# A change to a kernel

A Trainium2 kernel in Tile for eight cores. Each change is traced through the code before it is run; then its result is given, and at the end why.

## The inputs

From the reference program:

~~~python
kernel_name = 'mk_prb_d2_jaxref_r8_db9777'
~~~

The reference program's inputs, by name, type and shape, before any split over the cores:

~~~text
L0_attn_x: bfloat16 [8, 512, 128]
L0_attn_W1q: bfloat16 [128, 128]
L0_attn_b1q: bfloat16 [128]
L0_attn_W2q: bfloat16 [128, 128]
L0_attn_b2q: bfloat16 [128]
L0_attn_W1k: bfloat16 [128, 128]
L0_attn_b1k: bfloat16 [128]
L0_attn_W2k: bfloat16 [128, 128]
L0_attn_b2k: bfloat16 [128]
L0_attn_W1v: bfloat16 [128, 128]
L0_attn_b1v: bfloat16 [128]
L0_attn_W2v: bfloat16 [128, 128]
L0_attn_b2v: bfloat16 [128]
L0_attn_ln_w: bfloat16 [128]
L0_attn_ln_b: bfloat16 [128]
L0_ffn_w_gate: bfloat16 [352, 128]
L0_ffn_w_up: bfloat16 [352, 128]
L0_ffn_w_down: bfloat16 [128, 352]
L1_attn_Wq: bfloat16 [128, 1024]
L1_attn_bq: bfloat16 [1024]
L1_attn_Wk: bfloat16 [128, 64]
L1_attn_bk: bfloat16 [64]
L1_attn_Wv: bfloat16 [128, 64]
L1_attn_bv: bfloat16 [64]
L1_attn_Wo: bfloat16 [1024, 128]
L1_attn_bo: bfloat16 [128]
L1_ffn_Wg: bfloat16 [128, 8]
L1_ffn_bg: bfloat16 [8]
L1_ffn_W1: bfloat16 [8, 128, 512]
L1_ffn_b1: bfloat16 [8, 512]
L1_ffn_W2: bfloat16 [8, 512, 128]
L1_ffn_b2: bfloat16 [8, 128]
~~~

## The kernel

This version passes the check below. Lines that stand in the diff are not repeated here, as marked.

~~~python
from concourse import mybir
import concourse.bass as bass
dt = mybir.dt
F32 = dt.float32
BF = dt.bfloat16
# ... lines 6 to 11 stand in the diff
    every = ("core_a", "core_b", "hbm")
    return {
        "L0_attn_x": (every, None, None),
        "L0_ffn_w_gate": (every, None),
        "L0_ffn_w_up": (every, None),
        "L0_ffn_w_down": (every, None),
    }
def tok4(ap, b):
# ... lines 20 to 49 stand in the diff
    ve = pool.tile([128, n], F32, name="ve", tag=tag + "ve")
    rs = pool.tile([128, n], F32, name="rs", tag=tag + "rs")
    nm = pool.tile([128, n], F32, name="nm", tag=tag + "nm")
    for k in range(n):
        nc.vector.bn_stats(st[:, k, :], src(k))
        nc.vector.bn_aggr(mv[:, k, :], st[:, k, :])
    nc.vector.tensor_scalar(ve[:], mv[:, :, 1], eps, None, A.add)
    nc.gpsimd.tensor_tensor(rs[:], ve[:], mhalf[:, 0:n], A.pow)
    return mv, rs, nm
def neg_mean(nc, mv, rs, nm):
    nc.vector.scalar_tensor_tensor(nm[:], mv[:, :, 0], -1.0, rs[:], A.mult, A.mult)
def kernel(tc, ins, outs):
    nc = tc.nc
# ... lines 63 to 71 stand in the diff
        nc.sync.dma_start(out=x_sb[:], in_=ins["L0_attn_x"][0].rearrange("(b p) c -> p b c", p=128))
        wraw = wp.tile([88, 192], BF, name="wraw")
        nc.scalar.dma_start(out=wraw[0:44, 0:128], in_=ins["L0_ffn_w_gate"][:, :])
        nc.scalar.dma_start(out=wraw[44:88, 0:128], in_=ins["L0_ffn_w_up"][:, :])
        nc.scalar.dma_start(out=wraw[:, 128:192], in_=ins["L0_ffn_w_down"][:, :].flatten().rearrange("(p e) -> p e", e=64))
        w0 = {}
        for nm in ["W1q", "W1k", "W1v", "W2q", "W2k", "W2v"]:
            w0[nm] = wp.tile([128, 128], BF, name=nm)
        for nm in ["W1q", "W1k", "W1v"]:
            nc.sync.dma_start(out=w0[nm][:], in_=ins["L0_attn_" + nm][:, :])
        rows = wp.tile([16, 128], BF, name="rows")
        for i, nm in enumerate(["b1q", "b1k", "b1v", "b2q", "b2k"]):
            nc.sync.dma_start(out=rows[i:i + 1, :], in_=ins["L0_attn_" + nm][:].unsqueeze(0))
        for nm in ["W2q", "W2k", "W2v"]:
            nc.sync.dma_start(out=w0[nm][:], in_=ins["L0_attn_" + nm][:, :])
        nc.sync.dma_start(out=rows[5:13, :], in_=ins["L1_attn_bq"][:].rearrange("(j f) -> j f", f=128))
        nc.sync.dma_start(out=rows[13:14, 0:64], in_=ins["L1_attn_bk"][:].unsqueeze(0))
        nc.sync.dma_start(out=rows[13:14, 64:128], in_=ins["L1_attn_bk"][:].unsqueeze(0))
        NR = 14
        b2v_r = wp.tile([1, 128], BF, name="b2v_r")
        nc.sync.dma_start(out=b2v_r[:], in_=ins["L0_attn_b2v"][:].unsqueeze(0))
        lnw = wp.tile([128, 128], BF, name="lnw")
        nc.sync.dma_start(out=lnw[:], in_=ins["L0_attn_ln_w"][:].unsqueeze(0).to_broadcast([128, 128]))
        lnb = wp.tile([1, 128], BF, name="lnb")
        nc.sync.dma_start(out=lnb[:], in_=ins["L0_attn_ln_b"][:].unsqueeze(0))
        wk2 = wp.tile([128, 128], BF, name="wk2")
        nc.sync.dma_start(out=wk2[:, 0:64], in_=ins["L1_attn_Wk"][:, :])
        nc.sync.dma_start(out=wk2[:, 64:128], in_=ins["L1_attn_Wk"][:, :])
        wq = wp.tile([128, 1024], BF, name="wq")
        nc.sync.dma_start(out=wq[:], in_=ins["L1_attn_Wq"][:, :])
        wv = wp.tile([128, 64], BF, name="wv")
        nc.sync.dma_start(out=wv[:], in_=ins["L1_attn_Wv"][:, :])
        bv_r = wp.tile([1, 64], BF, name="bv_r")
        nc.sync.dma_start(out=bv_r[:], in_=ins["L1_attn_bv"][:].unsqueeze(0))
        wgt = wp.tile([128, 8], BF, name="wgt")
        nc.sync.dma_start(out=wgt[:], in_=ins["L1_ffn_Wg"][:, :])
        bg_r = wp.tile([1, 8], BF, name="bg_r")
        nc.sync.dma_start(out=bg_r[:], in_=ins["L1_ffn_bg"][:].unsqueeze(0))
        b2o = wp.tile([8, 128], BF, name="b2o")
        nc.sync.dma_start(out=b2o[:], in_=ins["L1_ffn_b2"][:, :])
        bo_r = wp.tile([1, 128], BF, name="bo_r")
        nc.sync.dma_start(out=bo_r[:], in_=ins["L1_attn_bo"][:].unsqueeze(0))
        b1r = wp.tile([8, 512], BF, name="b1r")
        nc.sync.dma_start(out=b1r[:], in_=ins["L1_ffn_b1"][:, :])
        mhalf = wp.tile([128, 4], F32, name="mhalf")
        V.memset(mhalf[:], -0.5)
        ones1 = wp.tile([1, 128], BF, name="ones1")
        V.memset(ones1[:], 1.0)
        onesc = wp.tile([128, 1], BF, name="onesc")
        V.memset(onesc[:], 1.0)
        cmean = wp.tile([128, 128], BF, name="cmean")
        V.memset(cmean[:], -0.125 / 256.0)
# ... lines 124 to 129 stand in the diff
        G.memset(ident[:], 0.0)
        G.affine_select(out=ident[:], in_=ident[:], compare_op=A.not_equal, fill=1.0, base=0, pattern=[[-1, 128]], channel_multiplier=1)
        identf = wp.tile([128, 128], F32, name="identf")
# ... lines 133 to 159 stand in the diff
            s1, s2 = cc.sems
            i1 = cc.remote_dma_broadcast_einops(gu_all[:], gu_my[:], remote_sem=s1, repeat="R p f -> S p R f")
# ... lines 162 to 169 stand in the diff
        for t in (wo[0:1, 0, 0:1], w1[0:1, 0, 0:1], w2[0:1, 0, 0, 0:1]):
            G.tensor_copy(t, gu_all[0:1, 0, 0:1])
# ... lines 172 to 192 stand in the diff
            ps = bank("qk0_ps")
            T.matmul(ps[:], lhsT=w0["W2" + n][:], rhs=hT[n][:], start=True, stop=True)
            qk0[n] = sb.tile([128, 512], BF, name="qk0" + n)
            S.activation(qk0[n][:], ps[:], AF.Identity, bias=cols[:, 3 + i:4 + i])
        qT0, kT0 = qk0["q"], qk0["k"]
        vps = bank("v0_ps")
        for b in range(4):
            T.matmul(vps[:, b * 128:(b + 1) * 128], lhsT=hT["v"][:, b * 128:(b + 1) * 128], rhs=w0["W2v"][:], start=True, stop=False)
# ... lines 201 to 216 stand in the diff
            n = 512 - 128 * jb
            T.matmul(ps[:, 0:n], lhsT=kT0[:, jb * 128:(jb + 1) * 128], rhs=qT0[:, jb * 128:512], start=True, stop=True)
# ... lines 219 to 298 stand in the diff
        rsum = sb.tile([128, 16, 4], F32, name="rsum")
        att = sb.tile([128, 4, 128], F32, name="att")
        pts = {}
        def qproj(j):
# ... lines 303 to 448 stand in the diff
                    hp = slice(hh * 64, hh * 64 + 64)
                    for ib in range(4):
                        c = slice(ib * 128, (ib + 1) * 128)
                        ps = two("s2_ps")
                        T.matmul(ps[:, 0, :], lhsT=qT[hp, j, c], rhs=kT[hp, :], start=True, stop=True)
                        mx = wk.tile([128, 1], F32, name="mx")
                        V.tensor_reduce(mx[:], ps[:, 0, :], X, A.max)
                        V.tensor_scalar(mx[:], mx[:], -0.125, None, A.mult)
                        p2 = wk.tile([128, 512], BF, name="p2")
                        S.activation(p2[:], ps[:, 0, :], AF.Exp, bias=mx[:], scale=0.125)
                        tp = bank("p2T_ps", BF)
                        for t in range(4):
# ... lines 461 to 487 stand in the diff
            cc.remote_dma_broadcast_einops(every[:], res[:].rearrange("p a b -> p (a b)"), remote_sem=recv, repeat="R p f -> S p R f")
            cc.wait_inc(recv, 16, acquire=[every[:]])
        nc.sync.dma_start(out=out[:, :, :].rearrange("r (p b) c -> p r b c", b=4), in_=every[:].rearrange("p r (b c) -> p r b c", c=128))
~~~

## The check

Each version is built for the chip and then run in the instruction-level simulator with its race detector on. The run must end, and the outputs must be finite and agree with the reference within bounds. A version can fail by a data race, a semaphore race, a deadlock, NaN or inf, wrong values, a read of memory that it has not written, or a refusal by the build. The simulator fills memory that was never written with NaN and refuses most reads of bytes that still belong to an earlier tile. Tile gives a tile its slot at its first write; tiles of one tag take their slots in the order in which the code first writes them, while other ready work may be reordered; a deadlock over slots is found when the kernel is built.

## Change 1, to the kernel above

~~~diff
--- before.py
+++ after.py
@@ -6,6 +6,7 @@
 A = mybir.AluOpType
 AF = mybir.ActivationFunctionType
 X = mybir.AxisListType.X
+ET = mybir.EngineType
 FR = dt.float32r
 SIXTH = (1.0 + 2.0**-17) / 6.0
 def input_shard_spec():
@@ -20,30 +21,45 @@
     return ap.rearrange("p (a b) -> p a b", b=4)[:, :, b]
 def bc(ap, n):
     return ap.unsqueeze(len(ap.shape)).to_broadcast(list(ap.shape) + [n])
-def fp4_scale(nc, pool, src, nb, tag, parts=128):
+def fp4_steps(nc, pool, src, nb, tag, scaled, parts=128):
+    n = nb * 16
+    p = slice(0, parts)
+    V = nc.vector
     amax = pool.tile([128, nb], F32, name="q_amax", tag=tag + "a")
     sc = pool.tile([128, nb], F32, name="q_sc", tag=tag + "s")
     inv = pool.tile([128, nb], F32, name="q_inv", tag=tag + "i")
-    p = slice(0, parts)
-    nc.vector.tensor_reduce(amax[p, :], src.rearrange("p (a b) -> p a b", b=16), X, A.max, apply_absolute_value=True)
-    nc.vector.tensor_scalar(sc[p, :], amax[p, :], SIXTH, 1e-12, A.mult, A.max)
-    nc.vector.reciprocal(inv[p, :], sc[p, :])
-    return sc, inv
-def fp4_round(nc, pool, src, inv, nb, tag, parts=128):
-    n = nb * 16
-    p = slice(0, parts)
-    blk = lambda t: t.rearrange("p (a b) -> p a b", b=16)
-    V = nc.vector
     xn = pool.tile([128, n], F32, name="q_xn", tag=tag + "x")
+    ex = pool.tile([128, n], dt.int32, name="q_ex", tag=tag + "b")
     c = pool.tile([128, n], BF, name="q_c", tag=tag + "c")
     t = pool.tile([128, n], BF, name="q_t", tag=tag + "t")
+    V.tensor_reduce(amax[p, :], blk(src), X, A.max, apply_absolute_value=True)
+    yield
+    V.tensor_scalar(sc[p, :], amax[p, :], SIXTH, 1e-12, A.mult, A.max)
+    yield
+    V.reciprocal(inv[p, :], sc[p, :])
+    yield
     V.tensor_tensor(blk(xn[p, :]), blk(src), bc(inv[p, :], 16), A.mult)
-    ex = pool.tile([128, n], dt.int32, name="q_ex", tag=tag + "b")
+    yield
     V.tensor_scalar(ex[p, :], xn[p, :].bitcast(dt.int32), 0x7F800000, None, A.bitwise_and)
+    yield
     V.tensor_scalar(c[p, :], ex[p, :].bitcast(F32), 1.0, 96.0, A.max, A.mult)
+    yield
     V.tensor_tensor(t[p, :], xn[p, :], c[p, :], A.add)
+    yield
     V.tensor_tensor(t[p, :], t[p, :], c[p, :], A.subtract)
-    return t
+    yield
+    for eng, dst, c0, w in scaled:
+        eng.tensor_tensor(blk(dst), blk(t[p, c0:c0 + w]), bc(sc[p, c0 // 16:(c0 + w) // 16], 16), A.mult)
+        yield
+def blk(ap):
+    return ap.rearrange("p (a b) -> p a b", b=16)
+def run(*gens, n=None):
+    gens = list(gens)
+    while gens and n != 0:
+        for g in list(gens):
+            if next(g, gens) is gens:
+                gens.remove(g)
+        n = None if n is None else n - 1
 def ln_stats(nc, pool, src, eps, mhalf, tag, n=1):
     st = pool.tile([128, n, 6], F32, name="st", tag=tag + "st")
     mv = pool.tile([128, n, 2], F32, name="mv", tag=tag + "mv")
@@ -63,9 +79,10 @@
     V, S, G, T = nc.vector, nc.scalar, nc.gpsimd, nc.tensor
     out = outs[0]
     with tc.sbuf_pool(name="w", bufs=1) as wp, tc.sbuf_pool(name="sb", bufs=1) as sb, \
-            tc.sbuf_pool(name="wk", bufs=2) as wk, tc.psum_pool(name="ps", bufs=1) as pp:
+            tc.sbuf_pool(name="wk", bufs=2) as wk, tc.psum_pool(name="ps", bufs=1) as pp, \
+            tc.manual_schedule(engines={ET.PE, ET.Activation, ET.DVE, ET.Pool}):
         def bank(name, dtype=F32):
-            return pp.tile([128, 512 if dtype == F32 else 1024], dtype, name=name, tag="b", bufs=4)
+            return pp.tile([128, 512 if dtype == F32 else 1024], dtype, name=name, tag="b", bufs=3)
         def two(name):
             return pp.tile([128, 2, 512], F32, name=name, tag="S", bufs=2)
         x_sb = wp.tile([128, 4, 128], BF, name="x_sb")
@@ -124,6 +141,11 @@
         v_aug = sb.tile([128, 4, 65], BF, name="v_aug")
         V.memset(v_aug[:], 1.0)
         g9 = sb.tile([128, 4, 8], BF, name="g9")
+        hq = [sb.tile([128, 384], BF, name="hq%d" % b) for b in range(4)]
+        for b in range(4):
+            V.memset(hq[b][:, 352:384], 0.0)
+        wdq = sb.tile([128, 384], BF, name="wdq")
+        V.memset(wdq[:, 352:384], 0.0)
         dummy = wp.tile([1, 4], F32, name="dummy")
         S.activation(dummy[:, 0:1], mhalf[0:1, 0:1], AF.Gelu)
         ident = wp.tile([128, 128], BF, name="ident")
@@ -133,27 +155,32 @@
         G.tensor_copy(identf[:], ident[:])
         identr = wp.tile([128, 128], FR, name="identr")
         G.tensor_copy(identr[:], ident[:])
+        lower = wp.tile([128, 8, 8], BF, name="lower")
+        G.memset(lower[:], 1.0)
+        G.affine_select(out=lower[:], in_=lower[:], compare_op=A.is_gt, fill=0.0, base=0, pattern=[[1, 8], [-1, 8]], channel_multiplier=0)
         maskT = wp.tile([128, 128], BF, name="maskT")
         G.memset(maskT[:], 1.0)
         G.affine_select(out=maskT[:], in_=maskT[:], compare_op=A.is_ge, fill=0.0, base=0, pattern=[[1, 128]], channel_multiplier=-1)
-        blk = lambda t: t.rearrange("p (a b) -> p a b", b=16)
         xn = sb.tile([128, 4, 128], F32, name="xn")
         xnb = sb.tile([128, 4, 128], BF, name="xnb")
         mv, rs, nm = ln_stats(nc, sb, lambda b: x_sb[:, b, :], 1e-5, mhalf, "l0", 4)
+        wgu = sb.tile([88, 128], F32, name="wgu")
+        wdn = sb.tile([88, 64], BF, name="wdn")
+        wq4 = fp4_steps(nc, sb, wraw[:], 12, "qw", [(V, wgu[:], 0, 128), (V, wdn[:], 128, 64)], parts=88)
+        run(wq4, n=6)
         neg_mean(nc, mv, rs, nm)
         for b in range(4):
             S.activation(xnb[:, b, :], x_sb[:, b, :], AF.Identity, bias=nm[:, b:b + 1], scale=rs[:, b:b + 1])
             V.tensor_scalar(xn[:, b, :], x_sb[:, b, :], mv[:, b, 0:1], rs[:, b:b + 1], A.subtract, A.mult)
-        wsc, winv = fp4_scale(nc, sb, wraw[:], 12, "qw", parts=88)
-        wt = fp4_round(nc, sb, wraw[:], winv, 12, "qw", parts=88)
-        wgu = sb.tile([88, 128], F32, name="wgu")
-        V.tensor_tensor(blk(wgu[:]), blk(wt[0:88, 0:128]), bc(wsc[0:88, 0:8], 16), A.mult)
-        wdn = sb.tile([88, 64], BF, name="wdn")
-        V.tensor_tensor(blk(wdn[:]), blk(wt[0:88, 128:192]), bc(wsc[0:88, 8:12], 16), A.mult)
+            run(wq4, n=1)
+        rps = bank("rps", BF)
+        T.transpose(rps[:, 0:NR], rows[0:NR, :], ident[0:NR, 0:NR])
+        cols = wp.tile([128, NR], F32, name="cols")
         ps = bank("wgu_ps")
         T.transpose(ps[:, 0:88], wgu[:], identf[0:88, 0:88])
         gu_my = sb.tile([128, 88], FR, name="gu_my")
         S.copy(gu_my[:], ps[:, 0:88])
+        S.copy(cols[:], rps[:, 0:NR])
         gu_all = sb.tile([128, 8, 88], FR, name="gu_all")
         wd_all = nc.dram_tensor("wd_all", [8, 88, 64], BF, kind="Internal")
         with tc.collective(replica_groups=[list(range(8))], shared_outs=[gu_all[:], wd_all[:, :, :]], sems=2) as cc:
@@ -162,8 +189,7 @@
             i2 = cc.remote_dma_broadcast_einops(wd_all[:, :, :], wdn[:], remote_sem=s2, repeat="R p f -> S R p f")
             cc.wait_inc(s1, i1, acquire=[gu_all[:]])
             cc.wait_inc(s2, i2, acquire=[wd_all[:, :, :]])
-        wdq = sb.tile([128, 352], BF, name="wdq")
-        nc.sync.dma_start(out=wdq[:], in_=wd_all[:, :, :].rearrange("r p f -> (r p f)").rearrange("(a n) -> a n", n=352))
+        nc.sync.dma_start(out=wdq[:, 0:352], in_=wd_all[:, :, :].rearrange("r p f -> (r p f)").rearrange("(a n) -> a n", n=352))
         wo = wp.tile([128, 8, 128], BF, name="wo")
         w1 = wp.tile([128, 8, 512], BF, name="w1")
         w2 = wp.tile([128, 8, 4, 128], BF, name="w2")
@@ -172,21 +198,21 @@
         nc.sync.dma_start(out=wo[:], in_=ins["L1_attn_Wo"][:, :].rearrange("(j p) f -> p j f", p=128))
         nc.sync.dma_start(out=w1[:], in_=ins["L1_ffn_W1"][:, :, :].rearrange("e f h -> f e h"))
         nc.sync.dma_start(out=w2[:], in_=ins["L1_ffn_W2"][:, :, :].rearrange("e (p c) f -> p e c f", c=4))
-        rps = bank("rps", BF)
-        T.transpose(rps[:, 0:NR], rows[0:NR, :], ident[0:NR, 0:NR])
-        cols = wp.tile([128, NR], F32, name="cols")
-        S.copy(cols[:], rps[:, 0:NR])
+        xq = sb.tile([128, 4, 128], F32, name="xq")
+        half = lambda t, g: t[:, 2 * g:2 * g + 2, :].rearrange("p a b -> p (a b)")
+        run(*[fp4_steps(nc, sb, half(xn, g), 16, "qx%d" % g, [(V, half(xq, g), 0, 256)]) for g in range(2)])
         ps = bank("xnT_ps", BF)
         for b in range(4):
             T.transpose(ps[:, b * 128:(b + 1) * 128], xnb[:, b, :], ident[:])
         xnT = sb.tile([128, 512], BF, name="xnT")
         S.copy(xnT[:], ps[:, 0:512])
-        hT = {}
+        hT, hps = {}, {}
         for i, n in enumerate("qkv"):
-            ps = bank("h_ps")
-            T.matmul(ps[:], lhsT=w0["W1" + n][:], rhs=xnT[:], start=True, stop=True)
+            hps[n] = bank("h_ps")
+            T.matmul(hps[n][:], lhsT=w0["W1" + n][:], rhs=xnT[:], start=True, stop=True)
+        for i, n in enumerate("qkv"):
             hT[n] = sb.tile([128, 512], BF, name="h" + n)
-            S.activation(hT[n][:], ps[:], AF.Gelu, bias=cols[:, i:i + 1])
+            S.activation(hT[n][:], hps[n][:], AF.Gelu, bias=cols[:, i:i + 1])
         S.activation(dummy[:, 1:2], hT["v"][0:1, 0:1], AF.Silu)
         qk0 = {}
         for i, n in enumerate("qk"):
@@ -201,16 +227,19 @@
             T.matmul(vps[:, b * 128:(b + 1) * 128], lhsT=ones1[:], rhs=b2v_r[:], start=False, stop=True)
         v0 = sb.tile([128, 4, 128], BF, name="v0")
         S.copy(v0[:].rearrange("p a b -> p (a b)"), vps[:])
-        xq = sb.tile([128, 4, 128], F32, name="xq")
-        xf = xn[:].rearrange("p a b -> p (a b)")
-        xsc, xinv = fp4_scale(nc, sb, xf, 32, "qx")
-        xt = fp4_round(nc, sb, xf, xinv, 32, "qx")
-        V.tensor_tensor(blk(xq[:].rearrange("p a b -> p (a b)")), blk(xt[:]), bc(xsc[:], 16), A.mult)
+        xqT = sb.tile([128, 512], FR, name="xqT")
         ps = bank("xqT_ps")
         for b in range(4):
             T.transpose(ps[:, b * 128:(b + 1) * 128], xq[:, b, :], identf[:])
-        xqT = sb.tile([128, 512], FR, name="xqT")
         S.copy(xqT[:], ps[:])
+        gus, sgs = {}, {}
+        def gate_up(b):
+            gus[b] = two("gu")
+            T.matmul(gus[b][:, 0, 0:352], lhsT=xqT[:, b * 128:(b + 1) * 128], rhs=gu_all[:, :, 0:44], start=True, stop=True)
+            T.matmul(gus[b][:, 1, 0:352], lhsT=xqT[:, b * 128:(b + 1) * 128], rhs=gu_all[:, :, 44:88], start=True, stop=True)
+        def silu(b):
+            sgs[b] = wk.tile([128, 352], F32, name="sg")
+            S.activation(sgs[b][:], gus[b][:, 0, 0:352], AF.Silu)
         sT = sb.tile([128, 4, 512], BF, name="sT")
         for jb in range(4):
             ps = bank("s0_ps")
@@ -219,80 +248,100 @@
             V.tensor_tensor(sT[:, jb, jb * 128:(jb + 1) * 128], ps[:, 0:128], maskT[:], A.mult)
             if n > 128:
                 S.copy(sT[:, jb, (jb + 1) * 128:512], ps[:, 128:n])
-        o0 = bank("o0_ps")
+        gate_up(0)
+        gate_up(1)
+        silu(0)
+        silu(1)
+        o0 = pp.tile([128, 512], F32, name="o0_ps", tag="fin", bufs=1)
         on = sb.tile([128, 4, 128], F32, name="on")
         for ib in range(4):
             for jb in range(ib + 1):
                 T.matmul(o0[:, ib * 128:(ib + 1) * 128], lhsT=sT[:, jb, ib * 128:(ib + 1) * 128], rhs=v0[:, jb, :], start=(jb == 0), stop=(jb == ib))
         mv, rs, nm = ln_stats(nc, sb, lambda b: o0[:, b * 128:(b + 1) * 128], 1e-5 * 128 * 256, mhalf, "l0o", 4)
-        neg_mean(nc, mv, rs, nm)
-        for ib in range(4):
-            S.activation(on[:, ib, :], o0[:, ib * 128:(ib + 1) * 128], AF.Identity, bias=nm[:, ib:ib + 1], scale=rs[:, ib:ib + 1])
-        G.tensor_tensor(on[:], on[:], lnw[:].unsqueeze(1).to_broadcast([128, 4, 128]), A.mult)
-        hq = {}
-        for b in range(4):
-            gu = two("gu")
-            T.matmul(gu[:, 0, 0:352], lhsT=xqT[:, b * 128:(b + 1) * 128], rhs=gu_all[:, :, 0:44], start=True, stop=True)
-            T.matmul(gu[:, 1, 0:352], lhsT=xqT[:, b * 128:(b + 1) * 128], rhs=gu_all[:, :, 44:88], start=True, stop=True)
-            sg = wk.tile([128, 352], F32, name="sg")
-            S.activation(sg[:], gu[:, 0, 0:352], AF.Silu)
-            h = wk.tile([128, 352], F32, name="h")
-            V.tensor_tensor(h[:], sg[:], gu[:, 1, 0:352], A.mult)
-            hsc, hinv = fp4_scale(nc, wk, h[:], 22, "qh")
-            ht = fp4_round(nc, wk, h[:], hinv, 22, "qh")
-            hq[b] = wk.tile([128, 352], BF, name="hq", bufs=4)
-            G.tensor_tensor(blk(hq[b][:]), blk(ht[:]), bc(hsc[:], 16), A.mult)
         ps = bank("wdT_ps", BF)
         wdT = sb.tile([128, 3, 128], BF, name="wdT")
-        for a, n in ((0, 128), (1, 128), (2, 96)):
-            T.transpose(ps[0:n, a * 128:(a + 1) * 128], wdq[:, a * 128:a * 128 + n], ident[:])
-        S.copy(wdT[:, 0:2, :].rearrange("p a b -> p (a b)"), ps[:, 0:256])
-        S.copy(wdT[0:96, 2, :], ps[0:96, 256:384])
-        S.activation(dummy[:, 2:3], sg[0:1, 0:1], AF.Exp)
-        hqT = sb.tile([128, 3, 512], BF, name="hqT")
+        for a in range(3):
+            T.transpose(ps[:, a * 128:(a + 1) * 128], wdq[:, a * 128:(a + 1) * 128], ident[:])
+        wdT_ps = ps
         x1 = sb.tile([128, 4, 128], F32, name="x1")
         xn2 = sb.tile([128, 4, 128], BF, name="xn2")
         xT = sb.tile([128, 512], BF, name="xT")
         kT = sb.tile([128, 512], BF, name="kT")
         qT = sb.tile([128, 8, 512], BF, name="qT")
         nb = sb.tile([128, 1], F32, name="nb")
-        for b in range(4):
-            c = slice(b * 128, (b + 1) * 128)
+        hqT = [sb.tile([128, 3, 128], BF, name="hqT%d" % b) for b in range(4)]
+        def hquant(b, last):
+            h = wk.tile([128, 352], F32, name="h")
+            V.tensor_tensor(h[:], sgs[b][:], gus[b][:, 1, 0:352], A.mult)
+            yield
+            yield from fp4_steps(nc, wk, h[:], 22, "qh", [(last, hq[b][:, 0:352], 0, 352)])
+        dps = {}
+        def down0(b):
             ps = bank("hT_ps", BF)
-            for a, n in ((0, 128), (1, 128), (2, 96)):
-                T.transpose(ps[0:n, a * 128:(a + 1) * 128], hq[b][:, a * 128:a * 128 + n], ident[:])
-            S.copy(hqT[:, 0:2, c], ps[:, 0:256].rearrange("p (a b) -> p a b", b=128))
-            S.copy(hqT[0:96, 2, c], ps[0:96, 256:384])
-            dps = bank("d_ps")
-            T.matmul(dps[:, 0:128], lhsT=ident[:], rhs=x_sb[:, b, :], start=True, stop=False)
-            T.matmul(dps[:, 0:128], lhsT=ones1[:], rhs=lnb[:], start=False, stop=False)
-            for a, n in ((0, 128), (1, 128), (2, 96)):
-                T.matmul(dps[:, 0:128], lhsT=hqT[0:n, a, c], rhs=wdT[0:n, a, :], start=False, stop=(a == 2))
-            V.tensor_tensor(x1[:, b, :], dps[:, 0:128], on[:, b, :], A.add)
-            mv, rs, nm = ln_stats(nc, wk, lambda k: x1[:, b, :], 1e-5, mhalf, "l1")
-            V.tensor_scalar(xn2[:, b, :], x1[:, b, :], mv[:, 0, 0:1], rs[:], A.subtract, A.mult)
+            for a in range(3):
+                T.transpose(ps[:, a * 128:(a + 1) * 128], hq[b][:, a * 128:(a + 1) * 128], ident[:])
+            S.copy(hqT[b][:].rearrange("p a b -> p (a b)"), ps[:, 0:384])
+            dps[b] = bank("d_ps")
+            T.matmul(dps[b][:, 0:128], lhsT=ident[:], rhs=x_sb[:, b, :], start=True, stop=False)
+            T.matmul(dps[b][:, 0:128], lhsT=ones1[:], rhs=lnb[:], start=False, stop=False)
+            for a in range(3):
+                T.matmul(dps[b][:, 0:128], lhsT=hqT[b][:, a, :], rhs=wdT[:, a, :], start=False, stop=(a == 2))
+        lns = {}
+        def norm1(g):
+            for b in (2 * g, 2 * g + 1):
+                V.tensor_tensor(x1[:, b, :], dps[b][:, 0:128], on[:, b, :], A.add)
+            lns[g] = ln_stats(nc, wk, lambda k: x1[:, 2 * g + k, :], 1e-5, mhalf, "l1", 2)
+        def front(g):
+            mv, rs, nm = lns[g]
             ps = bank("xT_ps", BF)
-            T.transpose(ps[:, 0:128], xn2[:, b, :], ident[:])
-            S.copy(xT[:, c], ps[:, 0:128])
-            if b % 2:
-                c = slice((b - 1) * 128, (b + 1) * 128)
-                ps = bank("k_ps")
-                T.matmul(ps[:, 0:256], lhsT=wk2[:], rhs=xT[:, c], start=True, stop=True)
-                T.matmul(ps[:, 256:512], lhsT=wq[:, 0:128], rhs=xT[:, c], start=True, stop=True)
-                V.tensor_scalar(kT[:, c], ps[:, 0:256], cols[:, 13:14], None, A.add)
-                S.activation(qT[:, 0, c], ps[:, 256:512], AF.Identity, bias=cols[:, 5:6])
-            if b == 1:
-                smp = two("smp")
-                T.matmul(smp[:, 0, 0:256], lhsT=qT[0:64, 0, 0:128], rhs=kT[0:64, 0:256], start=True, stop=True)
-                T.matmul(smp[:, 1, 0:256], lhsT=qT[64:128, 0, 0:128], rhs=kT[64:128, 0:256], start=True, stop=True)
-                rm = sb.tile([128, 2], F32, name="rm")
-                V.tensor_reduce(rm[:], smp[:, :, 0:256], X, A.max)
-                rmb = sb.tile([128, 2], BF, name="rmb")
-                V.tensor_copy(rmb[:], rm[:])
-                nbp = bank("nb_ps")
-                T.matmul(nbp[:, 0:1], lhsT=cmean[:], rhs=rmb[:, 0:1], start=True, stop=False)
-                T.matmul(nbp[:, 0:1], lhsT=cmean[:], rhs=rmb[:, 1:2], start=False, stop=True)
-                V.tensor_scalar(nb[:], nbp[:, 0:1], 20.0, None, A.subtract)
+            for k in range(2):
+                b = 2 * g + k
+                V.tensor_scalar(xn2[:, b, :], x1[:, b, :], mv[:, k, 0:1], rs[:, k:k + 1], A.subtract, A.mult)
+                T.transpose(ps[:, k * 128:(k + 1) * 128], xn2[:, b, :], ident[:])
+            c = slice(g * 256, (g + 1) * 256)
+            S.copy(xT[:, c], ps[:, 0:256])
+            kps = bank("k_ps")
+            qps = bank("q0_ps")
+            T.matmul(kps[:, 0:256], lhsT=wk2[:], rhs=xT[:, c], start=True, stop=True)
+            T.matmul(qps[:, 0:256], lhsT=wq[:, 0:128], rhs=xT[:, c], start=True, stop=True)
+            V.tensor_scalar(kT[:, c], kps[:, 0:256], cols[:, 13:14], None, A.add)
+            S.activation(qT[:, 0, c], qps[:, 0:256], AF.Identity, bias=cols[:, 5:6])
+        q0, q1 = hquant(0, G), hquant(1, G)
+        run(q0, q1, n=4)
+        neg_mean(nc, mv, rs, nm)
+        for ib in range(4):
+            S.activation(on[:, ib, :], o0[:, ib * 128:(ib + 1) * 128], AF.Identity, bias=nm[:, ib:ib + 1], scale=rs[:, ib:ib + 1])
+        S.copy(wdT[:].rearrange("p a b -> p (a b)"), wdT_ps[:, 0:384])
+        G.tensor_tensor(on[:], on[:], lnw[:].unsqueeze(1).to_broadcast([128, 4, 128]), A.mult)
+        gate_up(2)
+        gate_up(3)
+        silu(2)
+        silu(3)
+        S.activation(dummy[:, 2:3], sgs[3][0:1, 0:1], AF.Exp)
+        run(q0, q1)
+        down0(0)
+        down0(1)
+        q2, q3 = hquant(2, G), hquant(3, V)
+        run(q2, q3, n=5)
+        norm1(0)
+        run(q2, q3, n=2)
+        front(0)
+        run(q2, q3)
+        down0(2)
+        down0(3)
+        smp = two("smp")
+        T.matmul(smp[:, 0, 0:256], lhsT=qT[0:64, 0, 0:128], rhs=kT[0:64, 0:256], start=True, stop=True)
+        T.matmul(smp[:, 1, 0:256], lhsT=qT[64:128, 0, 0:128], rhs=kT[64:128, 0:256], start=True, stop=True)
+        rm = sb.tile([128, 2], F32, name="rm")
+        V.tensor_reduce(rm[:], smp[:, :, 0:256], X, A.max)
+        rmb = sb.tile([128, 2], BF, name="rmb")
+        V.tensor_copy(rmb[:], rm[:])
+        norm1(1)
+        nbp = bank("nb_ps")
+        T.matmul(nbp[:, 0:1], lhsT=cmean[:], rhs=rmb[:, 0:1], start=True, stop=False)
+        T.matmul(nbp[:, 0:1], lhsT=cmean[:], rhs=rmb[:, 1:2], start=False, stop=True)
+        V.tensor_scalar(nb[:], nbp[:, 0:1], 20.0, None, A.subtract)
+        front(1)
         ao = sb.tile([128, 4, 1024], BF, name="ao")
         aoT = sb.tile([128, 8, 512], BF, name="aoT")
         sums = sb.tile([128, 16, 4], F32, name="sums")
@@ -303,146 +352,177 @@
             ps = bank("q_ps")
             T.matmul(ps[:], lhsT=wq[:, j * 128:(j + 1) * 128], rhs=xT[:], start=True, stop=True)
             V.tensor_scalar(qT[:, j, :], ps[:], cols[:, 5 + j:6 + j], None, A.add)
-        def scores(j):
-            pts[j] = []
-            for t in range(4):
-                ps = two("s_ps")
-                for hh in range(2):
-                    T.matmul(ps[:, hh, :], lhsT=kT[hh * 64:hh * 64 + 64, t * 128:(t + 1) * 128], rhs=qT[hh * 64:hh * 64 + 64, j, :], start=True, stop=True)
-                pt = wk.tile([128, 2, 512], BF, name="pt", tag="pt", bufs=10)
-                S.activation(pt[:], ps[:], AF.Exp, bias=nb[:], scale=0.125)
-                pts[j].append(pt)
-        def av(j):
+        def scores(j, t):
+            ps = two("s_ps")
             for hh in range(2):
-                ops = bank("o_ps")
-                ov = ops[:, 0:260].rearrange("p (a b) -> p a b", b=65)
-                for ib in range(4):
-                    for t in range(4):
-                        T.matmul(ov[:, ib, :], lhsT=pts[j][t][:, hh, ib * 128:(ib + 1) * 128], rhs=v_aug[:, t, :], start=(t == 0), stop=(t == 3))
-                hd = 2 * j + hh
-                V.tensor_copy(sums[:, hd, :], ov[:, :, 64])
-                V.reciprocal(rsum[:, hd, :], sums[:, hd, :])
-                V.tensor_tensor(ao[:, :, hd * 64:(hd + 1) * 64], ov[:, :, 0:64], bc(rsum[:, hd, :], 64), A.mult)
-        def rest(fin):
-            T.matmul(fin[:], lhsT=ones1[:], rhs=bo_r[:].unsqueeze(1).to_broadcast([1, 4, 128]), start=True, stop=False)
-            for b in range(4):
-                T.matmul(fin[:, b * 128:(b + 1) * 128], lhsT=tok4(x1T[:], b), rhs=identr[:], start=False, stop=False)
-                T.matmul(fin[:, b * 128:(b + 1) * 128], lhsT=gT[:, b * 128:(b + 1) * 128], rhs=b2o[:], start=False, stop=False)
-        def wo_mm(j, fin):
+                T.matmul(ps[:, hh, :], lhsT=kT[hh * 64:hh * 64 + 64, t * 128:(t + 1) * 128], rhs=qT[hh * 64:hh * 64 + 64, j, :], start=True, stop=True)
+            pt = wk.tile([128, 2, 512], BF, name="pt", tag="pt", bufs=10)
+            S.activation(pt[:], ps[:], AF.Exp, bias=nb[:], scale=0.125)
+            pts[j, t] = pt
+        def av(j, hh):
+            ops = bank("o_ps")
+            ov = ops[:, 0:260].rearrange("p (a b) -> p a b", b=65)
+            for ib in range(4):
+                for t in range(4):
+                    T.matmul(ov[:, ib, :], lhsT=pts[j, t][:, hh, ib * 128:(ib + 1) * 128], rhs=v_aug[:, t, :], start=(t == 0), stop=(t == 3))
+            hd = 2 * j + hh
+            V.tensor_copy(sums[:, hd, :], ov[:, :, 64])
+            V.reciprocal(rsum[:, hd, :], sums[:, hd, :])
+            V.tensor_tensor(ao[:, :, hd * 64:(hd + 1) * 64], ov[:, :, 0:64], bc(rsum[:, hd, :], 64), A.mult)
+        def ao_t(j):
             tp = bank("aoT_ps", BF)
             for b in range(4):
                 T.transpose(tp[:, b * 128:(b + 1) * 128], ao[:, b, j * 128:(j + 1) * 128], ident[:])
             V.tensor_copy(aoT[:, j, :], tp[:, 0:512])
+        def wo_mm(j, fin):
             for b in range(4):
                 T.matmul(fin[:, b * 128:(b + 1) * 128], lhsT=tok4(aoT[:, j, :], b), rhs=wo[:, j, :], start=False, stop=(j == 7 and b == 3))
-        scores(0)
-        vp = bank("v_ps")
-        for b in range(4):
-            T.matmul(vp[:, b * 64:(b + 1) * 64], lhsT=xT[:, b * 128:(b + 1) * 128], rhs=wv[:], start=True, stop=False)
-            T.matmul(vp[:, b * 64:(b + 1) * 64], lhsT=ones1[:], rhs=bv_r[:], start=False, stop=True)
-        V.tensor_copy(v_aug[:, :, 0:64], vp[:, 0:256].rearrange("p (a b) -> p a b", b=64))
-        qproj(1)
-        scores(1)
-        qproj(2)
-        lg = bank("lg_ps")
-        for b in range(4):
-            T.matmul(lg[:, b * 8:(b + 1) * 8], lhsT=tok4(xT[:], b), rhs=wgt[:], start=True, stop=False)
-            T.matmul(lg[:, b * 8:(b + 1) * 8], lhsT=ones1[:], rhs=bg_r[:], start=False, stop=True)
-        lgv = lg[:, 0:32].rearrange("p (a b) -> p a b", b=8)
-        gm = sb.tile([128, 4], F32, name="gm")
-        V.tensor_reduce(gm[:], lgv, X, A.max)
-        gz = sb.tile([128, 4, 8], F32, name="gz")
-        V.tensor_tensor(gz[:], lgv, bc(gm[:], 8), A.subtract)
-        ge = sb.tile([128, 4, 8], F32, name="ge")
-        S.activation(ge[:], gz[:], AF.Exp)
-        gs = sb.tile([128, 4], F32, name="gs")
-        V.tensor_reduce(gs[:], ge[:], X, A.add)
-        V.reciprocal(gs[:], gs[:])
-        gp = sb.tile([128, 4, 8], F32, name="gp")
-        V.tensor_tensor(gp[:], ge[:], bc(gs[:], 8), A.mult)
-        rank = sb.tile([128, 4, 8], F32, name="rank")
-        V.memset(rank[:], 0.0)
-        cmp = sb.tile([128, 4, 8], F32, name="cmp")
-        for e in range(8):
-            if e > 0:
-                V.tensor_tensor(cmp[:, :, 0:e], gp[:, :, e:e + 1].to_broadcast([128, 4, e]), gp[:, :, 0:e], A.is_gt)
-            V.tensor_tensor(cmp[:, :, e:8], gp[:, :, e:e + 1].to_broadcast([128, 4, 8 - e]), gp[:, :, e:8], A.is_ge)
-            V.memset(cmp[:, :, e:e + 1], 0.0)
-            V.tensor_tensor(rank[:], rank[:], cmp[:], A.add)
-        gsel = sb.tile([128, 4, 8], F32, name="gsel")
-        V.scalar_tensor_tensor(gsel[:], rank[:], 1.5, gp[:], A.is_lt, A.mult)
-        gs2 = sb.tile([128, 4], F32, name="gs2")
-        V.tensor_reduce(gs2[:], gsel[:], X, A.add)
-        V.tensor_scalar(gs2[:], gs2[:], 1e-8, None, A.add)
-        V.reciprocal(gs2[:], gs2[:])
+        def fin_x1(fin):
+            T.matmul(fin[:], lhsT=ones1[:], rhs=bo_r[:].unsqueeze(1).to_broadcast([1, 4, 128]), start=True, stop=False)
+            for b in range(4):
+                T.matmul(fin[:, b * 128:(b + 1) * 128], lhsT=tok4(x1T[:], b), rhs=identr[:], start=False, stop=False)
+        def fin_b2(fin):
+            for b in range(4):
+                T.matmul(fin[:, b * 128:(b + 1) * 128], lhsT=gT[:, b * 128:(b + 1) * 128], rhs=b2o[:], start=False, stop=False)
+        def vproj():
+            vp = bank("v_ps")
+            for b in range(4):
+                T.matmul(vp[:, b * 64:(b + 1) * 64], lhsT=xT[:, b * 128:(b + 1) * 128], rhs=wv[:], start=True, stop=False)
+                T.matmul(vp[:, b * 64:(b + 1) * 64], lhsT=ones1[:], rhs=bv_r[:], start=False, stop=True)
+            V.tensor_copy(v_aug[:, :, 0:64], vp[:, 0:256].rearrange("p (a b) -> p a b", b=64))
         gate = sb.tile([128, 4, 8], F32, name="gate")
-        V.tensor_tensor(gate[:], gsel[:], bc(gs2[:], 8), A.mult)
-        V.tensor_copy(g9[:], gate[:])
-        av(0)
-        qproj(3)
-        scores(2)
+        def gating():
+            lg = bank("lg_ps")
+            for b in range(4):
+                T.matmul(lg[:, b * 8:(b + 1) * 8], lhsT=tok4(xT[:], b), rhs=wgt[:], start=True, stop=False)
+                T.matmul(lg[:, b * 8:(b + 1) * 8], lhsT=ones1[:], rhs=bg_r[:], start=False, stop=True)
+            lgv = lg[:, 0:32].rearrange("p (a b) -> p a b", b=8)
+            gm = sb.tile([128, 4], F32, name="gm")
+            V.tensor_reduce(gm[:], lgv, X, A.max)
+            yield
+            gz = sb.tile([128, 4, 8], F32, name="gz")
+            V.tensor_tensor(gz[:], lgv, bc(gm[:], 8), A.subtract)
+            yield
+            ge = sb.tile([128, 4, 8], F32, name="ge")
+            S.activation(ge[:], gz[:], AF.Exp)
+            yield
+            gs = sb.tile([128, 4], F32, name="gs")
+            V.tensor_reduce(gs[:], ge[:], X, A.add)
+            yield
+            V.reciprocal(gs[:], gs[:])
+            yield
+            gp = sb.tile([128, 4, 8], F32, name="gp")
+            V.tensor_tensor(gp[:], ge[:], bc(gs[:], 8), A.mult)
+            yield
+            other = gp[:].unsqueeze(2).to_broadcast([128, 4, 8, 8])
+            mine = gp[:].unsqueeze(3).to_broadcast([128, 4, 8, 8])
+            gt = sb.tile([128, 4, 8, 8], BF, name="gt")
+            V.tensor_tensor(gt[:], other, mine, A.is_gt)
+            yield
+            eq = sb.tile([128, 4, 8, 8], BF, name="eq")
+            V.tensor_tensor(eq[:], other, mine, A.is_equal)
+            yield
+            V.tensor_tensor(eq[:], eq[:], lower[:].unsqueeze(1).to_broadcast([128, 4, 8, 8]), A.mult)
+            yield
+            V.tensor_tensor(gt[:], gt[:], eq[:], A.add)
+            yield
+            rank = sb.tile([128, 4, 8], F32, name="rank")
+            V.tensor_reduce(rank[:], gt[:], X, A.add)
+            yield
+            gsel = sb.tile([128, 4, 8], F32, name="gsel")
+            V.scalar_tensor_tensor(gsel[:], rank[:], 1.5, gp[:], A.is_lt, A.mult)
+            yield
+            gs2 = sb.tile([128, 4], F32, name="gs2")
+            V.tensor_reduce(gs2[:], gsel[:], X, A.add)
+            yield
+            V.tensor_scalar(gs2[:], gs2[:], 1e-8, None, A.add)
+            yield
+            V.reciprocal(gs2[:], gs2[:])
+            yield
+            V.tensor_tensor(gate[:], gsel[:], bc(gs2[:], 8), A.mult)
+            yield
+            V.tensor_copy(g9[:], gate[:])
+            yield
+            tp = bank("gT_ps", BF)
+            for b in range(4):
+                T.transpose(tp[0:8, b * 128:(b + 1) * 128], g9[:, b, :], ident[:])
+            V.tensor_copy(gT[:], tp[0:8, 0:512])
+            yield
         gT = sb.tile([8, 512], BF, name="gT")
-        tp = bank("gT_ps", BF)
-        for b in range(4):
-            T.transpose(tp[0:8, b * 128:(b + 1) * 128], g9[:, b, :], ident[:])
-        V.tensor_copy(gT[:], tp[0:8, 0:512])
-        ps = bank("x1T_ps")
-        for b in range(4):
-            T.transpose(ps[:, b * 128:(b + 1) * 128], x1[:, b, :], identf[:])
         x1T = sb.tile([128, 512], FR, name="x1T")
-        V.tensor_copy(x1T[:], ps[:])
-        ps = bank("b1T_ps", BF)
         b1T = wp.tile([128, 4, 8], F32, name="b1T")
-        for cc in range(4):
-            T.transpose(ps[:, cc * 8:cc * 8 + 8], b1r[:, :].rearrange("e (p c) -> e p c", c=4)[:, :, cc], ident[0:8, 0:8])
-        V.tensor_copy(b1T[:].rearrange("p a b -> p (a b)"), ps[:, 0:32])
-        fin = bank("fin_ps")
-        rest(fin)
-        wo_mm(0, fin)
-        for j in range(1, 8):
-            if j < 5:
-                qproj(j + 3)
-            if j < 6:
-                scores(j + 2)
-            av(j)
-            wo_mm(j, fin)
-        V.tensor_copy(att[:], fin[:].rearrange("p (a b) -> p a b", b=128))
-        smm = sb.tile([128, 2], F32, name="smm")
-        sflat = sums[:].rearrange("p a b -> p (a b)")
-        V.tensor_reduce(smm[:, 0:1], sflat, X, A.min)
-        V.tensor_reduce(smm[:, 1:2], sflat, X, A.max)
-        okl = sb.tile([128, 1], F32, name="okl")
-        V.tensor_scalar(okl[:], smm[:, 0:1], 1e-30, None, A.is_ge)
-        okb = sb.tile([128, 1], BF, name="okb")
-        V.scalar_tensor_tensor(okb[:], smm[:, 1:2], 1e30, okl[:], A.is_le, A.mult)
-        ps = bank("flag_ps")
-        T.matmul(ps[0:1, 0:1], lhsT=okb[:], rhs=onesc[:], start=True, stop=True)
-        flag = sb.tile([1, 1], dt.int32, name="flag")
-        V.tensor_copy(flag[:], ps[0:1, 0:1])
+        def x1_t():
+            ps = bank("x1T_ps")
+            for b in range(4):
+                T.transpose(ps[:, b * 128:(b + 1) * 128], x1[:, b, :], identf[:])
+            V.tensor_copy(x1T[:], ps[:])
+        def b1_t():
+            ps = bank("b1T_ps", BF)
+            for cc in range(4):
+                T.transpose(ps[:, cc * 8:cc * 8 + 8], b1r[:, :].rearrange("e (p c) -> e p c", c=4)[:, :, cc], ident[0:8, 0:8])
+            V.tensor_copy(b1T[:].rearrange("p a b -> p (a b)"), ps[:, 0:32])
+        gating_steps = gating()
+        fin = None
+        for s in range(32):
+            j, t = divmod(s, 4)
+            scores(j, t)
+            if s == 0:
+                qproj(1)
+                vproj()
+            elif s == 1:
+                qproj(2)
+            elif s == 2:
+                x1_t()
+            elif s == 3:
+                b1_t()
+            if j > 0:
+                if t == 0:
+                    if j == 2:
+                        fin = pp.tile([128, 512], F32, name="fin", tag="fin", bufs=1)
+                        fin_x1(fin)
+                    if j > 1:
+                        wo_mm(j - 2, fin)
+                    av(j - 1, 0)
+                elif t == 1:
+                    av(j - 1, 1)
+                elif t == 2:
+                    if j < 6:
+                        qproj(j + 2)
+                else:
+                    ao_t(j - 1)
+            if s > 1:
+                run(gating_steps, n=1)
+            if s == 25:
+                run(gating_steps)
+                fin_b2(fin)
         acc = sb.tile([128, 4, 128], F32, name="acc")
         res = sb.tile([128, 4, 128], BF, name="res")
-        hts = {}
-        def up(e):
-            hts[e] = wk.tile([128, 4, 512], BF, name="ht", tag="ht", bufs=3)
-            for cc in range(4):
-                if cc % 2 == 0:
-                    ups = two("up_ps")
-                T.matmul(ups[:, cc % 2, :], lhsT=w1[:, e, :].rearrange("f (p c) -> f p c", c=4)[:, :, cc], rhs=xT[:], start=True, stop=True)
-                S.activation(hts[e][:, cc, :], ups[:, cc % 2, :], AF.Gelu_apprx_tanh, bias=b1T[:, cc, e:e + 1])
-        def down(e):
-            yps = bank("y_ps")
-            dst = res if e == 7 else acc
-            for b in range(4):
-                for cc in range(4):
-                    T.matmul(yps[:, b * 128:(b + 1) * 128], lhsT=tok4(hts[e][:, cc, :], b), rhs=w2[:, e, cc, :], start=(cc == 0), stop=(cc == 3))
+        hts, yps = {}, {}
+        def up(u):
+            ups = two("up_ps")
+            e, h = divmod(u, 2)
+            hts[u] = wk.tile([128, 2, 512], BF, name="ht", tag="ht", bufs=4)
+            for k in range(2):
+                T.matmul(ups[:, k, :], lhsT=w1[:, e, :].rearrange("f (p c) -> f p c", c=4)[:, :, 2 * h + k], rhs=xT[:], start=True, stop=True)
+            for k in range(2):
+                S.activation(hts[u][:, k, :], ups[:, k, :], AF.Gelu_apprx_tanh, bias=b1T[:, 2 * h + k, e:e + 1])
+        def down(u):
+            e, h = divmod(u, 2)
+            if h == 0:
+                yps[e] = bank("y_ps")
+            for k in range(2):
+                for b in range(4):
+                    T.matmul(yps[e][:, b * 128:(b + 1) * 128], lhsT=tok4(hts[u][:, k, :], b), rhs=w2[:, e, 2 * h + k, :], start=(h == 0 and k == 0 and b == 0), stop=(h == 1 and k == 1 and b == 3))
+        def add_expert(e, dst):
             for b in range(4):
                 if e == 0:
-                    V.tensor_scalar(acc[:, b, :], yps[:, b * 128:(b + 1) * 128], gate[:, b, e:e + 1], None, A.mult)
+                    V.tensor_scalar(dst[:, b, :], yps[e][:, b * 128:(b + 1) * 128], gate[:, b, e:e + 1], None, A.mult)
                 else:
-                    V.scalar_tensor_tensor(dst[:, b, :], yps[:, b * 128:(b + 1) * 128], gate[:, b, e:e + 1], acc[:, b, :], A.mult, A.add)
+                    V.scalar_tensor_tensor(dst[:, b, :], yps[e][:, b * 128:(b + 1) * 128], gate[:, b, e:e + 1], acc[:, b, :], A.mult, A.add)
         def true_max_attention():
-            fin2 = pp.tile([128, 512], F32, name="fin2", tag="b", bufs=4)
-            rest(fin2)
+            fin2 = pp.tile([128, 512], F32, name="fin2", tag="fin", bufs=1)
+            fin_x1(fin2)
+            fin_b2(fin2)
             for j in range(8):
                 for hh in range(2):
                     hd = 2 * j + hh
@@ -461,27 +541,52 @@
                             T.transpose(tp[:, t * 128:(t + 1) * 128], p2[:, t * 128:(t + 1) * 128], ident[:])
                         p2T = wk.tile([128, 512], BF, name="p2T")
                         V.tensor_copy(p2T[:], tp[:, 0:512])
-                        o2 = bank("o2_ps")
+                        o2 = ps[:, 1, :]
                         for t in range(4):
                             T.matmul(o2[:, 0:65], lhsT=p2T[:, t * 128:(t + 1) * 128], rhs=v_aug[:, t, :], start=(t == 0), stop=(t == 3))
                         rz = wk.tile([128, 1], F32, name="rz")
                         V.reciprocal(rz[:], o2[:, 64:65])
                         V.tensor_scalar(ao[:, ib, hd * 64:(hd + 1) * 64], o2[:, 0:64], rz[:], None, A.mult)
+                ao_t(j)
                 wo_mm(j, fin2)
             V.tensor_copy(att[:], fin2[:].rearrange("p (a b) -> p a b", b=128))
         up(0)
-        for e in range(7):
-            if e < 6:
-                up(e + 1)
-            down(e)
-            if e == 5:
-                ok = nc.values_load(flag[0:1, 0:1], min_val=0, max_val=128)
-                with tc.If(ok < 128):
-                    true_max_attention()
-                V.tensor_tensor(acc[:], acc[:], att[:], A.add)
-            if e == 6:
-                up(7)
-        down(7)
+        wo_mm(6, fin)
+        av(7, 0)
+        up(1)
+        av(7, 1)
+        smm = sb.tile([128, 2], F32, name="smm")
+        sflat = sums[:].rearrange("p a b -> p (a b)")
+        V.tensor_reduce(smm[:, 0:1], sflat, X, A.min)
+        V.tensor_reduce(smm[:, 1:2], sflat, X, A.max)
+        okl = sb.tile([128, 1], F32, name="okl")
+        V.tensor_scalar(okl[:], smm[:, 0:1], 1e-30, None, A.is_ge)
+        okb = sb.tile([128, 1], BF, name="okb")
+        V.scalar_tensor_tensor(okb[:], smm[:, 1:2], 1e30, okl[:], A.is_le, A.mult)
+        down(0)
+        up(2)
+        ao_t(7)
+        down(1)
+        add_expert(0, acc)
+        flp = bank("flag_ps")
+        T.matmul(flp[0:1, 0:1], lhsT=okb[:], rhs=onesc[:], start=True, stop=True)
+        flag = sb.tile([1, 1], dt.int32, name="flag")
+        V.tensor_copy(flag[:], flp[0:1, 0:1])
+        up(3)
+        wo_mm(7, fin)
+        V.tensor_copy(att[:], fin[:].rearrange("p (a b) -> p a b", b=128))
+        for u in range(4, 16):
+            up(u)
+            down(u - 2)
+            if u % 2:
+                add_expert(u // 2 - 1, acc)
+        down(14)
+        down(15)
+        ok = nc.values_load(flag[0:1, 0:1], min_val=0, max_val=128)
+        with tc.If(ok < 128):
+            true_max_attention()
+        V.tensor_tensor(acc[:], acc[:], att[:], A.add)
+        add_expert(7, res)
         every = sb.tile([128, 8, 512], BF, name="every")
         with tc.collective(replica_groups=[list(range(8))], shared_outs=[every[:]], sems=1) as cc:
             (recv,) = cc.sems
~~~

### Trace

1. The diff in order.
 - `ET` is added, and `tc.manual_schedule` over PE, Activation, DVE and Pool.
 - `fp4_scale`/`fp4_round` become the generator `fp4_steps`, with a module-level `blk` and a `run` stepper.
 - PSUM tag "b" goes from 4 to 3 slots, and a new tag "fin" has 1.
 - `hq`, `wdq` and `wdT` are padded to 384 columns. `lower` is new.
 - Front end: `wq4` is interleaved, `rps`/`cols` move up, `xq` comes in two halves, and three `h_ps` are live at once.
 - `gate_up`, `silu`, `hquant`, `down0`, `norm1` and `front` replace the per-b loop.
 - Attention becomes a 32-step loop with `gating()` as a generator. Experts become half units, with one `start` per bank. The `If` moves behind `down(15)`.

2. PSUM space. "b" is 3 banks, "S" is 2 slots of `[128, 2, 512]` F32, so 4 banks, and "fin" is 1. That makes 8, the exact number of banks.

3. Does stepping `wq4` finish it before `wgu` and `wdn` are read? The steps are reduce, scale, reciprocal, xn, ex, c (6), then add, subtract, wgu, wdn (10). `run(wq4, n=6)` runs through c, and the four `run(wq4, n=1)` at b=0..3 run steps 7 to 10. The transpose of `wgu` and the send of `wdn` come afterwards. Slices: c0=128, w=64 takes scales 8:12, the last four of 12. The count closes exactly.

4. New fp4 operands. `half(xn, g)` merges two adjacent 128-column blocks into 256 columns, 16 blocks of 16, so the broadcast of `inv` matches. Pool reads only `t` and `sc` in SBUF and writes `hq`, so no PSUM operand reaches it. The PSUM read `gus[b][:, 1, 0:352]` stays on DVE, with one PSUM input.

5. Could fixed engine order and 3 "b" slots lock up in the front? First writes run rps, wgu_ps, xnT_ps, h_q, h_k, h_v. h_q and h_k need the rps and wgu_ps slots, freed by `S.copy(cols[:], ...)` and the `gu_my` copy, which precede. h_v needs xnT_ps, freed by the xnT copy that the matmul already awaits. The qk0 tiles then wait for the Gelu reads, earlier in ACT's order. xqT and the four s0 tiles are each read at once. No PE instruction awaits something behind itself.

6. Middle part. wdT_ps takes a slot and is read only at the later `S.copy(wdT...)`. That copy comes before `down0(0)`, and `gate_up(2)` and `gate_up(3)` use tag S. Then hT0, d0, hT1, d1: d1 takes hT0's slot, freed by its copy to `hqT[0]`. Live are d0 and d1, until `norm1(0)`. `front(0)` needs three tiles and follows `norm1(0)`. Likewise `nb_ps` follows `norm1(1)`, which frees d2 and d3. It closes.

7. Is `sg` (two slots) overwritten early? `silu(2)` takes slot 0 of sg. Its reader `V.tensor_tensor(h[:], sgs[b][:], ...)` is the first step of q0, issued by `run(q0, q1, n=4)` before `gate_up(2)`. The same step frees gus[0]. smp needs gus[2], read in the first step of q2, issued earlier. The "qh" tags have two slots: q0 and q1 finish in `run(q0, q1)` before q2 starts.

8. Names. `neg_mean(nc, mv, rs, nm)` after the definitions: do those names still mean o0's statistics? `front` binds `mv, rs, nm` locally, and `norm1` stores into `lns`. The outer ones are from "l0o". `on` is written by ACT, then multiplied on Pool, before `norm1(0)` reads it.

9. Padding: is anything unwritten read? `wdq[:, 352:384]` and `hq[b][:, 352:384]` are memset to 0, and the DMA fills 0:352. Three 128-column transposes cover 0:384 of the bank and the copies read 0:384. The third down matmul adds zero times zero in rows 96 to 127.

10. Gating. `lower` holds 1 where e - o > 0. `gt[e, o]` is gp[o] > gp[e], and equality counts only for lower o. The removed loop counted later e with `is_gt` and earlier ones with `is_ge`, so ties give the same rank. Small counts are exact in bf16. Operands have three free dimensions, within the three 3-D patterns that the Trainium skill (VectorE operands and state) gives this instruction, if partitions are apart.

11. Generator count: 18 yields, begun at s=2, so `gT` is written at s=19. `fin_b2` stands at s=25. lg_ps is held from s=2 to s=3, beside only b1T_ps.

12. Attention loop by hand. s=0: scores(0,0), qproj(1), v. s=6: qproj(3), needed at s=12. s=22: qproj(7), needed at s=28. `wo_mm(0)` at s=8 reads aoT[0], from `ao_t(0)` at s=7. At s=28 `wo_mm(5)` has `ao_t(5)` from s=27. `pt` has 10 slots: tile 4j is overwritten at step 4j+10 and last read by `av(j, 1)` at 4j+5. The last tiles, 28 to 31, are read after the loop with no further pt. `fin` reuses o0's bank, whose readers are long past. `fin_x1` opens the whole bank with `start=True` before any accumulation.

13. Expert accumulation, the most suspect change: `start=(h == 0 and k == 0 and b == 0)`. With columns b=1..3 never started, do stale sums remain? The Trainium skill (PSUM) says the first flag clears the bits of the whole 2 KiB bank on the quadrants written; M is 128, so all four quadrants. Columns 128:512 then have clear bits, so k=0 overwrites, and k=1 and the h=1 matmuls add. Had each b kept its own start inside the k loop, h=0's later b would only have cleared bits and lost sums; one start avoids that. TensorE's matmuls complete in program order.

14. Expert slots. `ht` has four: up(4) needs down(0), issued earlier; up(15) needs down(11), issued at u=13. y_ps0 is live from down(0) to `add_expert(0)`, with aoT_ps in between: two of three slots. For odd u, `add_expert(u // 2 - 1)` takes u=5 to e=1, after down(3), and u=15 to e=6, after down(13). `add_expert(7, res)` follows down(15).

15. Tail. `att` is copied from fin after `wo_mm(7)`, with stop at j=7, b=3. Flag inputs `sums` are complete after `av(7, 1)`. Inside the `If`, fin2 takes the one "fin" bank, already read out. yps[7] holds one "b" slot, leaving two for p2T_ps and aoT_ps. `o2 = ps[:, 1, :]` is the second bank of its own pair, started at t=0. `acc` gets `att` before expert 7 is added.

16. Weighing. Space growth is small: `gt` and `eq` take 512 B each, while `ht` shrinks from 3 times 4 KiB to 4 times 2 KiB. No fault was found. How `manual_schedule` treats the collective's and the `If`'s instructions is not in the printed lines. The riskiest new access is the unstarted y_ps columns, closed by the bank-wide clear at `start=(h == 0 and k == 0 and b == 0)`. The forecast is a pass.

Verdict before the run: it passes the check (chance of passing: 80 in 100).

### Result

The version deadlocked.

~~~text
concourse.bass_interp.DeadlockException: Deadlock detected!
Tile p2T_ps_1581 (needed by I-1563, BassTileConditionalBlock from kernel.py::586) is waiting for a slot of tag 'b' of pool 'ps' (bufs=3); only 1 of that tag's slots is held (by y_ps_1532), but this control-flow block can't start until as many are free as its body uses.
If the tiles on a line above must be live at the same time, raise bufs= for their tag or give some of them another tag.
Core 0, ins I-2999, InstTensorTensor from kernel.py::588 deadlocked waiting for instruction I-2998, InstTensorCopy from kernel.py::552 to complete in instruction I-2999
Core 0, ins I-2999, InstTensorTensor from kernel.py::588 deadlocked waiting for instruction I-1563, BassTileConditionalBlock from kernel.py::586 to start in instruction I-2999
Core 0, ins I-3000, InstTensorScalarPtr from kernel.py::521 deadlocked waiting for instruction I-2999, InstTensorTensor from kernel.py::588 to complete in instruction I-3000
Core 0, ins I-3001, InstTensorScalarPtr from kernel.py::521 deadlocked waiting for instruction I-2999, InstTensorTensor from kernel.py::588 to complete in instruction I-3001
Core 0, ins I-3001, InstTensorScalarPtr from kernel.py::521 deadlocked waiting for instruction I-3000, InstTensorScalarPtr from kernel.py::521 to start in instruction I-3001
Core 0, ins I-3002, InstTensorScalarPtr from kernel.py::521 deadlocked waiting for instruction I-3001, InstTensorScalarPtr from kernel.py::521 to start in instruction I-3002
Core 0, ins I-3003, InstTensorScalarP
~~~

## Trying a fix

The `If` (I-1563, line 586) cannot start: `p2T_ps_1581` wants tag "b", whose 3 slots must be free for as many as the body uses. The body writes 64 `p2T_ps` tiles and 8 `aoT_ps` tiles, so it rotates through all 3, while `y_ps_1532`, expert 7's bank, holds one. Its readers are the line-521 instructions (I-3000, I-3001, I-3002 and I-3003) of `add_expert(7, res)`. They wait for I-2999, line 588, which adds `att` to `acc` and waits for the `If` and its line-552 copy: a circle. The message is cut after that. Moving the `If` between `down(15)` and `add_expert(7, res)` set it off. A repair can read `yps[7]` out before the `If`. Adding expert 7 into `acc` first does so without a fourth bank, which PSUM lacks.

~~~diff
--- before.py
+++ after.py
@@ -583,9 +583,9 @@
         down(14)
         down(15)
+        add_expert(7, acc)
         ok = nc.values_load(flag[0:1, 0:1], min_val=0, max_val=128)
         with tc.If(ok < 128):
             true_max_attention()
-        V.tensor_tensor(acc[:], acc[:], att[:], A.add)
-        add_expert(7, res)
+        V.tensor_tensor(res[:], acc[:], att[:], A.add)
         every = sb.tile([128, 8, 512], BF, name="every")
         with tc.collective(replica_groups=[list(range(8))], shared_outs=[every[:]], sems=1) as cc:
~~~

`y_ps` for expert 7 now has its last read before the `If`, so all three "b" slots can come free; tag "fin" is free after the `att` copy, and both "S" slots after the last Gelu. The sum has the same terms, kept in float32 until the one rounding into `res`. No space is added. The remaining risk is a fault the slot deadlock hid, in the padded tiles, gating or the shared `y_ps` start, none of which has yet been run. Chance of passing: 84 in 100.

The patched version passed the check.

The run confirms that expert 7's bank, held across the `If`, was the fault; the patched version was not run on a chip. The patch cures it with both edits of its one hunk together, the moved `add_expert` and the sum written to `res`, neither tested alone. It gives up only adding `att` ahead of expert 7; the `If` stays behind `down(15)`. Placing the `If` before `down(14)`, which first writes `yps[7]`, would likely serve too. Whether the `If` body's arithmetic ran is not shown.

## Why change 1 failed

In the kernel before the change `down(5)` read its own `y_ps` tile ahead of the `If`, and `up(7)` and `down(7)` came after it, so no `y_ps` tile spanned the block.

On a chip. The build stops while the instructions are being ordered, so no program exists and nothing reaches a chip.

The trace in hindsight. Step 15 failed. It found the very tile, "yps[7] holds one "b" slot, leaving two for p2T_ps and aoT_ps", and then assumed without checking that the body could take slots one by one as they came free. It also listed the `att` add before expert 7 as a plain order of sums, although that order makes the tile's release wait for the block.

Given the rule in the message, the printed order of the last lines and the 72 "b" tiles that `true_max_attention` writes, through its own `bank(...)` call and through `ao_t`, set against `bufs=3`, are enough to find the circle. Step 14 noted that `add_expert(7, res)` follows `down(15)` but did not say that the `If` stands between them.

Step 16 ranked the `start` flags as the main risk; the patched version passed with them unchanged. Step 1 wrongly lists `wdT` among the tiles padded to 384 columns: its `[128, 3, 128]` tile is unchanged, and only the rows filled in its third block grew. This has no part in the failure. The bank total of step 2 and the expert order of step 14 hold.

To carry over. When a change moves a Tile `If` or lowers a tag's `bufs=`, list the tiles live across the block and check that each tag can come to have as many slots as the body uses, free or already held by tiles that the body itself uses, before it starts: no slot among them may be held by a tile that the body does not use and whose last reader waits for the block.
